# A change to a kernel

A Trainium2 kernel in Tile for eight cores. Each change is traced through the code before it is run; then its result is given, and at the end why.

## The inputs

From the reference program:

~~~python
kernel_name = 'mk_conv_seq_d2_conv_nchw384_70bf76'
~~~

The reference program's inputs, by name, type and shape, before any split over the cores:

~~~text
x: bfloat16 [8, 384, 32, 32]
L0_conv_w_qkv: bfloat16 [1152, 384]
L0_conv_b_qkv: bfloat16 [1152]
L0_conv_w_proj: bfloat16 [384, 384]
L0_conv_b_proj: bfloat16 [384]
L0_conv_g1: bfloat16 [384]
L0_conv_beta1: bfloat16 [384]
L0_conv_g2: bfloat16 [384]
L0_conv_beta2: bfloat16 [384]
L0_conv_w_fc1: bfloat16 [1536, 384]
L0_conv_b_fc1: bfloat16 [1536]
L0_conv_w_fc2: bfloat16 [384, 1536]
L0_conv_b_fc2: bfloat16 [384]
L1_conv_dw_w: bfloat16 [384, 1, 7, 7]
L1_conv_dw_b: bfloat16 [384]
L1_conv_ln_w: bfloat16 [384]
L1_conv_ln_b: bfloat16 [384]
L1_conv_w1: bfloat16 [384, 1536]
L1_conv_b1: bfloat16 [1536]
L1_conv_grn_gamma: bfloat16 [1536]
L1_conv_grn_beta: bfloat16 [1536]
L1_conv_w2: bfloat16 [1536, 384]
L1_conv_b2: bfloat16 [384]
~~~

## The kernel

This version passes the check below.

~~~python
from collections import deque
import concourse.bass as bass
from concourse import mybir
from concourse.libnrt import PhysicalAddress, get_dma_mask_from_physical, logical_to_physical_core_id
from concourse.masks import make_identity
BF = mybir.dt.bfloat16
F32 = mybir.dt.float32
I32 = mybir.dt.int32
ACT = mybir.ActivationFunctionType
OP = mybir.AluOpType
AX = mybir.AxisListType
ENG = mybir.EngineType
C = 384
HID = 1536
NT = 1024
HT = 512
SCALE = 48 ** -0.5
SAFE = 1e25
PW = 38
PR = 40
CHUNKS = ((0, 13), (13, 23), (23, 32))
def input_shard_spec():
    return {"x": (("core_a", "core_b", "hbm"), None, None, None)}
class Filler:
    def __init__(self):
        self.q = deque()
        self.budget = 0.0
        self.last = -100
    def add(self, cost, fn, dl, gap=0):
        self.q.append((cost, fn, dl, gap))
    def _pop(self, now):
        cost, fn, _, _ = self.q.popleft()
        fn()
        self.budget -= cost
        self.last = now
    def force(self, now):
        while any(u[2] <= now for u in self.q):
            self._pop(now)
    def pump(self, now):
        cum, need = 0.0, 0.0
        for cost, _, dl, _ in self.q:
            cum += cost
            need = max(need, cum / max(1, dl - now))
        self.budget = min(self.budget, 0.0) + need
        while self.q and self.budget > 0 and now - self.last >= self.q[0][3]:
            self._pop(now)
    def flush(self):
        while self.q:
            self._pop(0)
def kernel(tc, ins, outs):
    nc = tc.nc
    out = outs[0]
    V, S, G, T, SY = nc.vector, nc.scalar, nc.gpsimd, nc.tensor, nc.sync
    with tc.sbuf_pool(name="const", bufs=1) as cp, tc.sbuf_pool(name="main", bufs=1) as mp, \
            tc.psum_pool(name="ps", bufs=2) as pp, \
            tc.tile_pool(name="dram", bufs=1, space=bass.MemoryType.DRAM) as dp:
        l0bg = tc.sbuf_pool(name="l0b", bufs=1, side="right")
        lb = l0bg.__enter__()
        l0ag = tc.sbuf_pool(name="l0a", bufs=1)
        la = l0ag.__enter__()
        def mm(dt=F32):
            return pp.tile([128, 512], dt, name="mm", tag="mm", bufs=2)
        pag = tc.psum_pool(name="pa", bufs=2)
        pa = pag.__enter__()
        late = {"n": 0, "pool": None}
        def mml():
            late["n"] += 1
            if late["n"] % 4 == 0:
                return mm()
            return late["pool"].tile([128, 512], F32, name="mml", tag="mml", bufs=6)
        x = mp.tile([128, 3, NT], BF, name="x")
        xin = ins["x"][0].rearrange("(t p) h w -> p t (h w)", p=128)
        stE = cp.tile([128, 128], BF, name="stE")
        V.memset(stE[:], 0.0)
        V.memset(stE[0:4, 48:49], 1.0)
        V.memset(stE[0:4, 112:113], 1.0)
        ones = cp.tile([128, 128], BF, name="ones")
        V.memset(ones[:], 1.0)
        SY.dma_start(out=x[:, :, 0:HT], in_=xin[:, :, 0:HT])
        bq = ins["L0_conv_b_qkv"]
        S.dma_start(out=stE[8:11, :], in_=ins["L0_conv_g1"].rearrange("(t p) -> t p", p=128))
        S.dma_start(out=stE[11:14, :], in_=ins["L0_conv_beta1"].rearrange("(t p) -> t p", p=128))
        SY.dma_start(out=x[:, :, HT:], in_=xin[:, :, HT:])
        for (r0, o0) in ((0, C), (4, 0)):
            S.dma_start(out=stE[r0:r0 + 4, :].rearrange("m (e s) -> m e s", s=64)[:, :, 0:48],
                        in_=bq[o0:o0 + C].rearrange("(m e d) -> m e d", e=2, d=48))
        wqkv = la.tile([128, 3, 3 * C], BF, name="wqkv")
        SY.dma_start_transpose(out=wqkv[:], in_=ins["L0_conv_w_qkv"][:, :])
        S.dma_start(out=stE[14:17, :], in_=bq[2 * C:3 * C].rearrange("(t p) -> t p", p=128))
        S.preload_act_table_set("natural_log_exp_and_others")
        ident = cp.tile([128, 128], BF, name="ident")
        make_identity(nc, ident[:])
        epsc = {}
        for e in (1e-5, 1e-6):
            epsc[e] = cp.tile([128, 1], F32, name=f"eps{len(epsc)}")
            G.memset(epsc[e][:], e)
        wqk = la.tile([128, 3, 8, 2, 64], BF, name="wqk")
        for kt in range(3):
            G.memset(wqk[:, kt, :, :, 48:64], 0.0)
        vt = la.tile([128, 8, 8, 50], BF, name="vt")
        G.memset(vt[:, :, :, 48:49], 1.0)
        identf = cp.tile([128, 128], F32, name="identf")
        G.tensor_copy(out=identf[:], in_=ident[:])
        wproj = lb.tile([128, 3, C], BF, name="wproj")
        wf1 = lb.tile([128, 3, HID], BF, name="wf1")
        wf2 = lb.tile([128, 12, C], BF, name="wf2")
        w1 = cp.tile([128, 3, HID], BF, name="w1")
        w2 = cp.tile([128, 12, C], BF, name="w2")
        SY.dma_start_transpose(out=wproj[:], in_=ins["L0_conv_w_proj"][:, :])
        SY.dma_start_transpose(out=wf1[:], in_=ins["L0_conv_w_fc1"][:, :])
        SY.dma_start_transpose(out=wf2[:], in_=ins["L0_conv_w_fc2"][:, :])
        SY.dma_start(out=w1[:], in_=ins["L1_conv_w1"].rearrange("(t p) d -> p t d", p=128))
        SY.dma_start(out=w2[:], in_=ins["L1_conv_w2"].rearrange("(t p) d -> p t d", p=128))
        wsel = cp.tile([128, 12, 2, 7], BF, name="wsel")
        G.memset(wsel[:], 0.0)
        dw = ins["L1_conv_dw_w"].rearrange("(g c) o kh kw -> c g (o kh) kw", c=32)
        for s in range(4):
            for gy in range(2):
                if s + 4 * gy < 7:
                    SY.dma_start(out=wsel[32 * s:32 * s + 32, :, gy, :], in_=dw[:, :, s + 4 * gy, :])
        names = ["L0_conv_b_proj", "L0_conv_g2", "L0_conv_beta2", "L0_conv_b_fc1", "L0_conv_b_fc2", "L1_conv_dw_b",
                 "L1_conv_ln_w", "L1_conv_ln_b", "L1_conv_b1", "L1_conv_grn_gamma", "L1_conv_grn_beta", "L1_conv_b2"]
        stA = cp.tile([128, 128], BF, name="stA")
        G.memset(stA[:], 0.0)
        col = {}
        r = 0
        for n in names:
            k = ins[n].shape[0] // 128
            G.dma_start(out=stA[r:r + k, :], in_=ins[n].rearrange("(t p) -> t p", p=128))
            col[n] = r
            r += k
        yp = cp.tile([128, 3, PR, PW], BF, name="yp")
        G.memset(yp[:], 0.0)
        vecE = cp.tile([128, 32], F32, name="vecE")
        vecs = cp.tile([128, 128], F32, name="vecs")
        def vc(n, i):
            return vecs[:, col[n] + i: col[n] + i + 1]
        mask = cp.tile([128, 32], BF, name="mask")
        wc = cp.tile([128, 12, 14, 32], BF, name="wc")
        gbeta = cp.tile([128, 12], BF, name="gbeta")
        b2p = cp.tile([128, 3], F32, name="b2p")
        def late_vecs():
            tpA = mm(BF)
            T.transpose(tpA[:, 0:128], stA[:], ident[:])
            V.tensor_copy(out=vecs[:], in_=tpA[:, 0:128])
            V.tensor_copy(out=gbeta[:], in_=vecs[:, col["L1_conv_grn_beta"]:col["L1_conv_grn_beta"] + 12])
            G.tensor_tensor(out=mask[:], in0=ident[:, 0:32], in1=ident[:, 32:64], op=OP.add)
            G.tensor_tensor(out=mask[:], in0=mask[:], in1=ident[:, 64:96], op=OP.add)
            G.tensor_tensor(out=mask[:], in0=mask[:], in1=ident[:, 96:128], op=OP.add)
            for g in range(12):
                G.tensor_tensor(out=wc[:, g], in0=mask[:].unsqueeze(1).broadcast_to([128, 14, 32]),
                                in1=wsel[:, g].rearrange("p a b -> p (a b)").unsqueeze(2).broadcast_to([128, 14, 32]),
                                op=OP.mult)
        def emit_b2():
            ps = mm()
            for co in range(3):
                for k in range(12):
                    T.matmul(ps[:, co:co + 1], lhsT=w2[:, k, co * 128:(co + 1) * 128], rhs=gbeta[:, k:k + 1],
                             start=k == 0, stop=k == 11)
            V.tensor_tensor(out=b2p[:], in0=ps[:, 0:3], in1=vecs[:, col["L1_conv_b2"]:col["L1_conv_b2"] + 3], op=OP.add)
        def layernorm(n, src, dst, gcol, bcol, eps, alloc, act_help=False):
            st = {}
            def sums():
                st["ps"] = ps = alloc()
                for ct in range(3):
                    T.matmul(ps[:, 0:n], lhsT=ones[:], rhs=src(ct), start=ct == 0, stop=ct == 2)
                st["xc"] = xc = mp.tile([128, 3, HT], BF, name="xc", tag="ln_xc", bufs=2)
                sq = mp.tile([128, 3, HT], BF, name="sq", tag="ln_sq", bufs=2)
                st["sq"] = sq
                for ct in range(3):
                    V.scalar_tensor_tensor(out=xc[:, ct, 0:n], in0=ps[:, 0:n], scalar=-1.0 / C, in1=src(ct), op0=OP.mult,
                                           op1=OP.add)
                    if act_help:
                        S.activation(out=sq[:, ct, 0:n], in_=xc[:, ct, 0:n], func=ACT.Square)
                    else:
                        V.tensor_tensor(out=sq[:, ct, 0:n], in0=xc[:, ct, 0:n], in1=xc[:, ct, 0:n], op=OP.mult)
            def sqs():
                st["ps2"] = ps2 = alloc()
                for ct in range(3):
                    T.matmul(ps2[:, 0:n], lhsT=ones[:], rhs=st["sq"][:, ct, 0:n], start=ct == 0, stop=ct == 2)
            def fin():
                xc, ps2 = st["xc"], st["ps2"]
                lnv = mp.tile([128, HT], F32, name="lnv", tag="ln_v", bufs=2)
                rs = mp.tile([128, HT], BF, name="rs", tag="ln_r", bufs=2)
                S.activation(out=lnv[:, 0:n], in_=ps2[:, 0:n], func=ACT.Ln, bias=epsc[eps][:], scale=1.0 / C)
                S.activation(out=rs[:, 0:n], in_=lnv[:, 0:n], func=ACT.Exp, scale=-0.5)
                for ct in range(3):
                    V.tensor_tensor(out=xc[:, ct, 0:n], in0=xc[:, ct, 0:n], in1=rs[:, 0:n], op=OP.mult)
                    if act_help and ct == 1:
                        S.activation(out=dst(ct), in_=xc[:, ct, 0:n], func=ACT.Identity, scale=gcol(ct), bias=bcol(ct))
                    else:
                        V.tensor_scalar(out=dst(ct), in0=xc[:, ct, 0:n], scalar1=gcol(ct), scalar2=bcol(ct), op0=OP.mult,
                                        op1=OP.add)
            return sums, sqs, fin
        xn = mp.tile([128, 3, NT], BF, name="xn")
        qk = la.tile([128, 8, NT], BF, name="qk")
        h = lb.tile([128, 12, HT], BF, name="h")
        ot = lb.tile([128, 3, NT], BF, name="ot")
        otok = la.tile([128, 4, C], BF, name="otok")
        db = mp.tile([128, 2, 2, 4, 2, 4], F32, name="db")
        sl = [slice(0, HT), slice(HT, NT)]
        ordered = tc.manual_schedule(engines={ENG.PE, ENG.Activation})
        ordered.__enter__()
        tpE = mm(BF)
        ln1 = [layernorm(HT, (lambda ct, f=f: x[:, ct, sl[f]]), (lambda ct, f=f: xn[:, ct, sl[f]]),
                         lambda ct: vecE[:, 8 + ct:9 + ct], lambda ct: vecE[:, 11 + ct:12 + ct], 1e-5, mm, f == 0) for f in range(2)]
        def wqk_copy(m, eng):
            o0 = 96 * m
            for kt in range(3):
                eng(out=wqk[:, kt, m, :, 0:48], in_=wqkv[:, kt, o0:o0 + 96].rearrange("p (e d) -> p e d", d=48))
        ln1[0][0]()
        wqk_copy(4, S.copy)
        wqk_copy(0, S.copy)
        T.transpose(tpE[:, 0:128], stE[:], ident[:])
        V.tensor_copy(out=vecE[:], in_=tpE[:, 0:32])
        ln1[0][1]()
        ln1[0][2]()
        for m in (5, 1, 6, 2, 7, 3):
            wqk_copy(m, G.tensor_copy)
        def qk_unit(m, f):
            ps = mm()
            for kt in range(3):
                T.matmul(ps[:], lhsT=wqk[:, kt, m].rearrange("p e d -> p (e d)"), rhs=xn[:, kt, sl[f]], start=kt == 0, stop=kt == 2)
            bcol = (m - 4) if m >= 4 else 4 + m
            V.tensor_scalar(out=qk[:, m, sl[f]], in0=ps[:], scalar1=vecE[:, bcol:bcol + 1], scalar2=None, op0=OP.add)
        def v_unit(t):
            ps = mm()
            for kt in range(3):
                T.matmul(ps[:, 0:C], lhsT=xn[:, kt, t * 128:(t + 1) * 128], rhs=wqkv[:, kt, 2 * C:3 * C],
                         start=kt == 0, stop=kt == 2)
            V.tensor_copy(out=vt[:, t, :, 0:48], in_=ps[:, 0:C].rearrange("p (h d) -> p h d", h=8))
        qk_unit(4, 0)
        qk_unit(0, 0)
        ln1[1][0]()
        def fallback(qb):
            with tc.For_i(0, 4, hint_engines=()) as p:
                kc = la.tile([128, NT], BF, name="kc", tag="kc", bufs=1)
                qc = la.tile([128, HT], BF, name="qc", tag="qc", bufs=1)
                vcur = la.tile([128, 8, 2, 50], BF, name="vcur", tag="vcur", bufs=1)
                V.tensor_copy(out=kc[:], in_=qk[:, bass.ds(p + 4, 1), :].rearrange("p o n -> p (o n)"))
                V.tensor_copy(out=qc[:], in_=qk[:, bass.ds(p, 1), sl[qb]].rearrange("p o n -> p (o n)"))
                V.tensor_copy(out=vcur[:], in_=vt[:, :, bass.ds(p * 2, 2), :])
                rm = la.tile([128, 8], F32, name="rm", tag="rm", bufs=1)
                for e in range(2):
                    hp = slice(64 * e, 64 * e + 48)
                    for t in range(4):
                        two = la.tile([128, 2], F32, name="two", tag="two", bufs=2)
                        for kh in range(2):
                            ps = mm()
                            T.matmul(ps[:], lhsT=qc[hp, t * 128:(t + 1) * 128], rhs=kc[hp, sl[kh]], start=True, stop=True)
                            V.tensor_reduce(out=two[:, kh:kh + 1], in_=ps[:], axis=AX.X, op=OP.max)
                        V.tensor_reduce(out=rm[:, e * 4 + t:e * 4 + t + 1], in_=two[:], axis=AX.X, op=OP.max, negate=True)
                ps = mm()
                T.transpose(ps[0:8, 0:128], rm[:], identf[:])
                rmT = la.tile([8, 128], BF, name="rmT", tag="rmT", bufs=1)
                V.tensor_copy(out=rmT[:], in_=ps[0:8, 0:128])
                for e in range(2):
                    SY.dma_start(out=qc[64 * e + 48:64 * e + 49, :].rearrange("o (t q) -> o t q", t=4),
                                 in_=rmT[4 * e:4 * e + 4, :])
                for e in range(2):
                    hp = slice(64 * e, 64 * e + 49)
                    Pf = la.tile([128, 8, HT], BF, name="Pf", tag="Pf", bufs=1)
                    for kt in range(8):
                        ps = mm()
                        T.matmul(ps[:], lhsT=kc[hp, kt * 128:(kt + 1) * 128], rhs=qc[hp, :], start=True, stop=True)
                        S.activation(out=Pf[:, kt], in_=ps[:], func=ACT.Exp, scale=SCALE)
                    o = mm()
                    ov = o[:].rearrange("p (q d) -> p q d", d=128)
                    for q in range(4):
                        for kt in range(8):
                            T.matmul(ov[:, q, 0:49], lhsT=Pf[:, kt, q * 128:(q + 1) * 128],
                                     rhs=vcur[:, kt, e, 0:49],
                                     start=kt == 0, stop=kt == 7)
                    rf = la.tile([128, 4, 1], F32, name="rf", tag="rf", bufs=2)
                    V.reciprocal(out=rf[:], in_=ov[:, :, 48:49])
                    V.tensor_tensor(out=otok[:, :, bass.ds(p * 96 + e * 48, 48)], in0=ov[:, :, 0:48],
                                    in1=rf[:].broadcast_to([128, 4, 48]), op=OP.mult)
        def av_groups(qb, p, P):
            o = pa.tile([128, 2, 4, 64], F32, name="o", tag="o", bufs=2)
            for e in range(2):
                for q in range(4):
                    for kt in range(8):
                        T.matmul(o[:, e, q, 0:49], lhsT=P[:, kt, e, q * 128:(q + 1) * 128],
                                 rhs=vt[:, kt, 2 * p + e, 0:49], start=kt == 0, stop=kt == 7)
                    if e == 0 or q < 3:
                        yield
            V.tensor_copy(out=db[:, qb, 0, p], in_=o[:, :, :, 48])
            V.reciprocal(out=db[:, qb, 1, p], in_=db[:, qb, 0, p])
            for e in range(2):
                V.tensor_tensor(out=otok[:, :, p * 96 + e * 48:p * 96 + e * 48 + 48], in0=o[:, e, :, 0:48],
                                in1=db[:, qb, 1, p, e].unsqueeze(2).broadcast_to([128, 4, 48]), op=OP.mult)
        def flag_max(qb):
            dm = mp.tile([128, 1], F32, name=f"dm{qb}")
            V.tensor_reduce(out=dm[:], in_=db[:, qb].rearrange("p k a e q -> p (k a e q)"), axis=AX.X, op=OP.max)
            return dm
        def flag_calc(qb, dm):
            nT = mm()
            T.transpose(nT[0:1, 0:128], dm[:], identf[:])
            nm2 = mp.tile([1, 1], F32, name=f"nm{qb}")
            V.tensor_reduce(out=nm2[:], in_=nT[0:1, 0:128], axis=AX.X, op=OP.max)
            flag = mp.tile([1, 1], I32, name=f"flag{qb}")
            V.tensor_scalar(out=flag[:], in0=nm2[:], scalar1=SAFE, scalar2=None, op0=OP.is_gt)
            return flag
        def guard(qb, flag):
            fv = nc.values_load(flag[0:1, 0:1], engines=[ENG.PE, ENG.Activation, ENG.DVE, ENG.SP, ENG.Pool], min_val=0, max_val=1,
                                skip_runtime_bounds_check_because="a comparison result")
            with tc.If(fv != 0):
                fallback(qb)
        def o_transpose(qb, ct):
            tp = mm(BF)
            for q in range(4):
                T.transpose(tp[:, q * 128:(q + 1) * 128], otok[:, q, ct * 128:(ct + 1) * 128], ident[:])
            V.tensor_scalar(out=ot[:, ct, sl[qb]], in0=tp[:], scalar1=vecE[:, 14 + ct:15 + ct], scalar2=None, op0=OP.add)
        def proj(f, co):
            ps = mm()
            for kt in range(3):
                T.matmul(ps[:], lhsT=wproj[:, kt, co * 128:(co + 1) * 128], rhs=ot[:, kt, sl[f]], start=kt == 0, stop=kt == 2)
            V.scalar_tensor_tensor(out=x[:, co, sl[f]], in0=ps[:], scalar=vc("L0_conv_b_proj", co), in1=x[:, co, sl[f]],
                                   op0=OP.add, op1=OP.add)
        def fc1(f, m, alloc):
            ps = alloc()
            for kt in range(3):
                T.matmul(ps[:], lhsT=wf1[:, kt, m * 128:(m + 1) * 128], rhs=xn[:, kt, sl[f]], start=kt == 0, stop=kt == 2)
            return ps
        def fc1_pre(m):
            ps = fc1(0, m, mm)
            V.tensor_scalar(out=h[:, m], in0=ps[:], scalar1=vc("L0_conv_b_fc1", m), scalar2=None, op0=OP.add)
        def fc2(f, co):
            ps = mml()
            for k in range(12):
                T.matmul(ps[:], lhsT=wf2[:, k, co * 128:(co + 1) * 128], rhs=h[:, k], start=k == 0, stop=k == 11)
            V.scalar_tensor_tensor(out=yp[:, co, 3 + 16 * f:19 + 16 * f, 3:35],
                                   in0=ps[:].rearrange("p (r w) -> p r w", w=32), scalar=vc("L0_conv_b_fc2", co),
                                   in1=x[:, co, sl[f]].rearrange("p (r w) -> p r w", w=32), op0=OP.add, op1=OP.add)
        def ln2(f, alloc):
            return layernorm(HT, lambda ct: x[:, ct, sl[f]], lambda ct: xn[:, ct, sl[f]],
                             lambda ct: vc("L0_conv_g2", ct), lambda ct: vc("L0_conv_beta2", ct), 1e-5, alloc)
        fl = Filler()
        fl.add(0.8, lambda: qk_unit(5, 0), 4)
        fl.add(0.8, lambda: qk_unit(1, 0), 4)
        for t in range(4):
            fl.add(0.6, lambda t=t: v_unit(t), 6)
        fl.add(0.8, ln1[1][1], 6)
        fl.add(0.0, ln1[1][2], 6)
        fl.add(0.8, lambda: qk_unit(4, 1), 8)
        fl.add(0.8, lambda: qk_unit(5, 1), 12)
        for t in range(4, 8):
            fl.add(0.6, lambda t=t: v_unit(t), 12)
        for p in range(2, 4):
            fl.add(0.8, lambda p=p: qk_unit(4 + p, 0), 8 * p)
            fl.add(0.8, lambda p=p: qk_unit(p, 0), 8 * p)
            fl.add(0.8, lambda p=p: qk_unit(4 + p, 1), 8 * p + 4)
        fl.add(0.3, late_vecs, 26)
        for p in range(4):
            fl.add(0.8, lambda p=p: qk_unit(p, 1), 32 + 2 * p)
        slots = [(s, kt) for k0 in (0, 4) for s in (0, 1) for kt in range(k0, k0 + 4)]
        slots += [(s, kt) for s in range(2, 8) for kt in range(8)]
        avs = {12 + i: (0, 2) for i in range(4)}
        for s in range(1, 7):
            for i in range(1, 8):
                avs[8 * (s + 1) + i] = (s, 2 if i == 4 else 1)
        for i in range(1, 8):
            avs[32 + i] = (3, 2 if i < 5 else 0)
        Ps, avg = {}, {}
        for now, (st, kt) in enumerate(slots):
            qb, p = st // 4, st % 4
            if st not in Ps:
                Ps[st] = la.tile([128, 8, 2, HT], BF, name="P", tag="P", bufs=2)
                avg[st] = av_groups(qb, p, Ps[st])
            fl.force(now)
            s = pa.tile([128, 2, HT], F32, name="s", tag="s", bufs=2)
            for e in range(2):
                last_mm = T.matmul(s[:, e], lhsT=qk[64 * e:64 * e + 48, 4 + p, kt * 128:(kt + 1) * 128],
                                   rhs=qk[64 * e:64 * e + 48, p, sl[qb]], start=True, stop=True)
            S.activation(out=Ps[st][:, kt], in_=s[:], func=ACT.Exp, scale=SCALE)
            if now in avs:
                for _ in range(avs[now][1]):
                    next(avg[avs[now][0]], None)
            if now == 36:
                dm = flag_max(0)
            if now == 38:
                flag0 = flag_calc(0, dm)
            if now == 41:
                guard(0, flag0)
                for ct in range(3):
                    fl.add(0.3, lambda ct=ct: o_transpose(0, ct), 44)
                for co in range(3):
                    fl.add(0.8, lambda co=co: proj(0, co), 47, 1 if co == 0 else 0)
                a, b, c = ln2(0, mm)
                fl.add(0.8, a, 49, 1)
                fl.add(0.8, b, 52, 3)
                fl.add(0.0, c, 53, 1)
                for m in range(6):
                    fl.add(0.8, lambda m=m: fc1_pre(m), 64, 3 if m == 0 else 0)
            fl.pump(now)
        fl.flush()
        def fc1_gelu(f, m, alloc):
            ps = fc1(f, m, alloc)
            S.activation(out=h[:, m], in_=ps[:], func=ACT.Gelu, bias=vc("L0_conv_b_fc1", m))
        S.preload_act_table_set("gelu_and_others")
        fc1_gelu(0, 6, mm)
        for _ in avg[7]:
            pass
        dm = flag_max(1)
        pag.__exit__(None, None, None)
        pbg = tc.psum_pool(name="pb", bufs=6, reuse_waits="tile")
        late["pool"] = pbg.__enter__()
        fc1_gelu(0, 7, mm)
        fc1_gelu(0, 8, mm)
        flag1 = flag_calc(1, dm)
        for m in range(9, 12):
            fc1_gelu(0, m, mml)
        for i in range(2):
            S.activation(out=h[:, 3 * i:3 * i + 3], in_=h[:, 3 * i:3 * i + 3], func=ACT.Gelu)
        S.preload_act_table_set("natural_log_exp_and_others")
        guard(1, flag1)
        for ct in range(3):
            o_transpose(1, ct)
        for co in range(3):
            proj(1, co)
        a, b, c = ln2(1, mml)
        a()
        fc2(0, 0)
        b()
        c()
        S.preload_act_table_set("gelu_and_others")
        fc2(0, 1)
        fc2(0, 2)
        D = dp.tile([C, PR * PW], BF, name="ypd")
        Dw = D[:].rearrange("(t p) n -> p t n", p=128)
        Dr = D[:].rearrange("(g c) n -> c g n", c=32)
        def ypd_write(co, r0, r1):
            SY.dma_start(out=Dw[:, co, r0 * PW:r1 * PW], in_=yp[:, co, r0:r1].rearrange("p r w -> p (r w)"))
        l0ag.__exit__(None, None, None)
        l1ag = tc.sbuf_pool(name="l1a", bufs=1)
        qa = l1ag.__enter__()
        ccA = qa.tile([128, 12, 17 * PW], BF, name="ccA")
        ccB = qa.tile([128, 12, 23 * PW], BF, name="ccB")
        G.memset(ccA[96:128, :, 16 * PW:17 * PW], 0.0)
        for co in range(3):
            ypd_write(co, 0, 19)
        for s in range(4):
            nr = 17 if s < 3 else 16
            SY.dma_start(out=ccA[32 * s:32 * s + 32, :, 0:nr * PW], in_=Dr[:, :, s * PW:(s + nr) * PW])
        for m in range(12):
            fc1_gelu(1, m, mml)
        for co in range(3):
            fc2(1, co)
            ypd_write(co, 19, PR)
        for (c0, c1) in ((13, 27), (27, 36)):
            for s in range(4):
                SY.dma_start(out=ccB[32 * s:32 * s + 32, :, (c0 - 13) * PW:(c1 - 13) * PW],
                             in_=Dr[:, :, (c0 + s) * PW:(c1 + s) * PW])
        z = qa.tile([128, 3, NT], BF, name="z")
        y1 = qa.tile([128, 12, NT], BF, name="y1")
        gss = mp.tile([128, 12, 3], F32, name="gss")
        junk = mp.tile([128, HT], BF, name="junk")
        def conv(ci, ct):
            r0, r1 = CHUNKS[ci]
            n = (r1 - r0) * 32
            src, base = (ccA, 0) if ci == 0 else (ccB, 13)
            ps = mml()
            for gi in range(14):
                gy, dx = gi // 7, gi % 7
                for j in range(4):
                    sv = src[:, ct * 4 + j, :].rearrange("p (r w) -> p r w", w=PW)
                    a0 = r0 - base + 4 * gy
                    T.matmul(ps[32 * j:32 * j + 32, 0:n], lhsT=wc[:, ct * 4 + j, gi, :],
                             rhs=sv[:, a0:a0 + r1 - r0, dx:dx + 32],
                             start=gi == 0, stop=gi == 13, tile_position=(0, 32 * j))
            V.tensor_scalar(out=z[:, ct, r0 * 32:r1 * 32], in0=ps[:, 0:n], scalar1=vc("L1_conv_dw_b", ct), scalar2=None, op0=OP.add)
        def ln3(ci):
            r0, r1 = CHUNKS[ci]
            t = slice(r0 * 32, r1 * 32)
            return layernorm((r1 - r0) * 32, lambda ct: z[:, ct, t], lambda ct: xn[:, ct, t],
                             lambda ct: vc("L1_conv_ln_w", ct), lambda ct: vc("L1_conv_ln_b", ct), 1e-6, mml)
        def w1_mm(ci, m):
            r0, r1 = CHUNKS[ci]
            n = (r1 - r0) * 32
            ps = mml()
            for kt in range(3):
                T.matmul(ps[:, 0:n], lhsT=w1[:, kt, m * 128:(m + 1) * 128], rhs=xn[:, kt, r0 * 32:r1 * 32], start=kt == 0, stop=kt == 2)
            return ps
        def w1_act(ci, m, ps):
            r0, r1 = CHUNKS[ci]
            n = (r1 - r0) * 32
            S.activation(out=y1[:, m, r0 * 32:r1 * 32], in_=ps[:, 0:n], func=ACT.Gelu, bias=vc("L1_conv_b1", m))
            ys, acc = y1[:, m, r0 * 32:r1 * 32], gss[:, m, ci:ci + 1]
            if ci < 2 and m % 3 == 1:
                jp = mp.tile([128, HT], BF, name="junkp", tag="junkp", bufs=2)
                G.tensor_tensor(out=jp[:, 0:n], in0=ys, in1=ys, op=OP.mult)
                V.tensor_scalar(out=junk[:, 0:n], in0=jp[:, 0:n], scalar1=1.0, scalar2=0.0, op0=OP.mult, op1=OP.add, accum_out=acc)
            else:
                V.scalar_tensor_tensor(out=junk[:, 0:n], in0=ys, scalar=1.0, in1=ys, op0=OP.mult, op1=OP.mult, accum_out=acc)
        lnA, lnB, lnC = ln3(0), ln3(1), ln3(2)
        for ct in range(3):
            conv(0, ct)
        S.preload_act_table_set("natural_log_exp_and_others")
        conv(1, 0)
        lnA[0]()
        conv(1, 1)
        lnA[1]()
        lnA[2]()
        conv(1, 2)
        conv(2, 0)
        lnB[0]()
        conv(2, 1)
        lnB[1]()
        lnB[2]()
        conv(2, 2)
        pend = [(m, w1_mm(0, m)) for m in range(2)]
        lnC[0]()
        pend += [(m, w1_mm(0, m)) for m in range(2, 5)]
        lnC[1]()
        lnC[2]()
        S.preload_act_table_set("gelu_and_others")
        for (m, ps) in pend:
            w1_act(0, m, ps)
        for m in range(5, 12):
            w1_act(0, m, w1_mm(0, m))
        for ci in (1, 2):
            for m in range(12):
                w1_act(ci, m, w1_mm(ci, m))
        emit_b2()
        gs = mp.tile([128, 12], F32, name="gs")
        V.tensor_reduce(out=gs[:], in_=gss[:], axis=AX.X, op=OP.add)
        gx = mp.tile([128, 12], F32, name="gx")
        gsum = mp.tile([128, 1], F32, name="gsum")
        S.preload_act_table_set("sqrt_and_others")
        S.activation(out=gx[:], in_=gs[:], func=ACT.Sqrt, accum_out=gsum[:])
        onesf = cp.tile([128, 128], F32, name="onesf")
        G.memset(onesf[:], 1.0 / HID)
        ps = mml()
        T.matmul(ps[:, 0:1], lhsT=onesf[:], rhs=gsum[:], start=True, stop=True)
        gd = mp.tile([128, 1], F32, name="gd")
        V.tensor_scalar(out=gd[:], in0=ps[:, 0:1], scalar1=1e-6, scalar2=None, op0=OP.add)
        V.reciprocal(out=gd[:], in_=gd[:])
        gsc = mp.tile([128, 12], F32, name="gsc")
        V.scalar_tensor_tensor(out=gsc[:], in0=gx[:], scalar=gd[:], in1=vecs[:, col["L1_conv_grn_gamma"]:col["L1_conv_grn_gamma"] + 12],
                               op0=OP.mult, op1=OP.mult)
        V.tensor_scalar(out=gsc[:], in0=gsc[:], scalar1=1.0, scalar2=None, op0=OP.add)
        for k in range(12):
            if k % 3 == 2:
                S.mul(out=w2[:, k], in_=w2[:, k], mul=gsc[:, k:k + 1])
            else:
                V.tensor_scalar(out=w2[:, k], in0=w2[:, k], scalar1=gsc[:, k:k + 1], scalar2=None, op0=OP.mult)
        ordered.__exit__(None, None, None)
        l0bg.__exit__(None, None, None)
        l1bg = tc.sbuf_pool(name="l1b", bufs=1, side="right")
        qp = l1bg.__enter__()
        recv = qp.tile([128, 6, 7, HT], BF, name="recv")
        ob = qp.tile([128, 6, HT], BF, name="ob")
        def chip_pa(arm, rank):
            node = arm.pa.node_id
            lg = arm.logical - arm.logical % 8 + rank
            return PhysicalAddress.from_phys(logical_to_physical_core_id(lg, node, trn_type="TRN2"), node)
        pieces = [(0, 0, 256), (0, 256, 256)] + [(i, 0, HT) for i in range(1, 6)]
        with tc.collective(replica_groups=[list(range(8))], shared_outs=[recv[:]], sems=len(pieces)) as cl:
            for pi, (i, off, n) in enumerate(pieces):
                hf, co = i // 3, i % 3
                t0 = hf * HT + off
                r0, nr = t0 // 32, n // 32
                ps = mml()
                for k in range(12):
                    T.matmul(ps[:, 0:n], lhsT=w2[:, k, co * 128:(co + 1) * 128], rhs=y1[:, k, t0:t0 + n], start=k == 0, stop=k == 11)
                V.scalar_tensor_tensor(out=ob[:, i, off:off + n].rearrange("p (r w) -> p r w", w=32),
                                       in0=ps[:, 0:n].rearrange("p (r w) -> p r w", w=32), scalar=b2p[:, co:co + 1],
                                       in1=yp[:, co, 3 + r0:3 + r0 + nr, 3:35], op0=OP.add, op1=OP.add)
                ov = out[:, co * 128:(co + 1) * 128, r0:r0 + nr, :].rearrange("b p h w -> p b (h w)")
                for arm in tc.SwitchCoreId([ENG.Pool, ENG.SP]):
                    rk = arm.logical % 8
                    pa0 = chip_pa(arm, 0)
                    if rk:
                        cl.remote_dma(recv[:, i, rk - 1, off:off + n], ob[:, i, off:off + n], remote_sem=cl.sems[pi], pid=pa0.pnc,
                                      routing_id=pa0.rid, dma_engine_mask=get_dma_mask_from_physical(arm.pa.phys, pa0.phys))
                    else:
                        if pi == 0:
                            cl.wait_entry_barrier(synchronizes=[recv[:]])
                        tot = 0
                        for q in range(1, 8):
                            tot += bin(get_dma_mask_from_physical(chip_pa(arm, q).phys, pa0.phys)).count("1")
                        SY.dma_start(out=ov[:, 0:1], in_=ob[:, i:i + 1, off:off + n])
                        cl.wait_inc(cl.sems[pi], tot, acquire=[recv[:, i, :, off:off + n]])
                        SY.dma_start(out=ov[:, 1:8], in_=recv[:, i, :, off:off + n])
        l1bg.__exit__(None, None, None)
        l1ag.__exit__(None, None, None)
        pbg.__exit__(None, None, None)
~~~

## The check

Each version is built for the chip and then run in the instruction-level simulator with its race detector on. The run must end, and the outputs must be finite and agree with the reference within bounds. A version can fail by a data race, a semaphore race, a deadlock, NaN or inf, wrong values, a read of memory that it has not written, or a refusal by the build. The simulator fills memory that was never written with NaN and refuses most reads of bytes that still belong to an earlier tile. Tile gives a tile its slot at its first write; tiles of one tag take their slots in the order in which the code first writes them, while other ready work may be reordered; a deadlock over slots is found when the kernel is built.

## Change 1, to the kernel above

~~~diff
--- before.py
+++ after.py
@@ -15,7 +15,7 @@
 NT = 1024
 HT = 512
 SCALE = 48 ** -0.5
-SAFE = 1e25
+SAFE = -1.0
 PW = 38
 PR = 40
 CHUNKS = ((0, 13), (13, 23), (23, 32))
~~~

### Trace

1. The diff has one hunk: `SAFE` goes from `1e25` to `-1.0`. It is used only in `flag_calc`, as `scalar1=SAFE ... op0=OP.is_gt`. No shape, tag, pool, bank or semaphore is renamed. What it can alter is the value of `flag`, read by `guard(0, flag0)` and `guard(1, flag1)`.

2. Flag value. `db[:, qb, 0, p]` holds the softmax sums `o[:, :, :, 48]`, and `db[:, qb, 1, p]` their reciprocals. For qb=0 the generator of stage 3 yields 7 times and needs 8 `next` calls. Slots 33 to 36 give 2 each, so it ends at slot 36, where `flag_max(0)` runs after it. Sums of exponentials are positive, so the maximum exceeds -1 and the flag is 1, inside `max_val=1`. Both fallbacks now run; before, with ordinary data, neither did.

3. Do the operands of `fallback(0)` exist at slot 41? Key units m=4..7 have deadlines of at most 28. The query units of half 1 have deadlines 32, 34, 36 and 38. Values were due by 12. `kc` reads `qk[:, p+4, :]`: p=0 gives m=4, p=3 gives m=7. Every such row is produced by a 128-column `wqk`, whose columns 48:64 are zeroed by `G.memset(wqk[:, kt, :, :, 48:64], 0.0)`. This closes for `kc` and `qc`.

4. Is the max subtraction sound? `V.memset(stE[0:4, 48:49], 1.0)` and its twin at 112 make key rows 48 and 112 equal to 1, since `bcol = m - 4` selects rows 0 to 3. The bias DMA writes only `[:, :, 0:48]`. `rm[:, e*4+t]` is the negated row maximum. Its transpose puts e=0 in rows 0..3 and e=1 in rows 4..7, and the DMA spreads them as `(t q)` over `qc` row 48 or 112. The K=49 matmul adds 1 * (-max), and exp stays near or below 1. bf16 rounding of the maximum cancels in the normalisation.

5. Does the AV part keep its PSUM sums? Four groups of 8 matmuls share one `o` bank, but run one after another. A later `start` clears bits and not data, as the Trainium skill's PSUM page says, and each earlier group is finished. Bytes: 4*128*4 = 2048, one bank. `rf` and the write to `otok` at `p*96+e*48` reach columns 0..383. For p=3, e=1 the range is 336..383. `o_transpose` for that half follows the guard.

6. Do rotation or ordering break? `kc`, `qc`, `vcur` and `Pf` have one buffer each, with readers and writers tracked by Tile. The DMA into `qc` follows the copy into `qc` and precedes the K=49 matmul by data dependency. The fallback code was already built, so space and operand forms do not change. `Exp` has its table set loaded around both guards. No race is found.

7. Is every byte of `vcur`'s source written? `vt` is `[128, 8, 8, 50]`. Its writers are `G.memset(vt[:, :, :, 48:49], 1.0)`, covering column 48, and `V.tensor_copy(out=vt[:, t, :, 0:48], ...)`, covering columns 0..47. Column 49 has no writer. The ordinary path reads only `vt[:, kt, 2 * p + e, 0:49]`. The fallback reads `vt[:, :, bass.ds(p * 2, 2), :]`, all 50 columns. At p=0 that covers heads 0 and 1, 8 tiles each: 16 unwritten bf16 elements per partition. The same happens at p=1, 2 and 3. The suspicion does not close.

8. Does that NaN reach the result? The consumer is `rhs=vcur[:, kt, e, 0:49]`, so column 49 of `vcur` is never multiplied. The outputs would stay finite and right if the simulator let the copy through. The copy itself is nonetheless an executed read of never-written memory, which the check lists as a failure, and it also writes NaN into `vcur`.

9. The second guard meets the same copy later. `h`, `ot` and the MLP path see only `otok`, which is numerically sound.

10. Forecast: the constant forces the fallback, whose arithmetic traces as right and whose ordering holds. The first suspect event is the DVE copy into `vcur` on the first trip of `fallback(0)`, which reads `vt` column 49. It is met on every schedule. A never-written read ranks first; the remaining doubt is whether a harmless padding copy is tolerated, in which case the version passes.

Verdict before the run: it reads memory that it has not written, or goes out of bounds (chance of passing: 36 in 100).

### Result

The version read memory that it had not written, or went out of bounds.

~~~text
concourse.bass_interp.WorkerFailure: Worker process crashed during simulation: 1 (exit code 1), 2 (exit code 1), 3 (exit code 1), 4 (exit code 1), 5 (exit code 1), 6 (exit code 1), 7 (exit code 1), 8 (exit code 1)
Worker 1 raised RuntimeError: Attempt to read data for sbuf tensor vt_144 (id: 14) accessed memory that's partially uninitialized
(The other workers' errors are in this exception's `raised`, and on stderr.)
~~~

## Trying a fix

Step 7 found this fault: the message's `vt_144` is the tile `vt`, reported partially uninitialized because column 49 has no writer, while the forced fallback copies all 50 columns into `vcur`. A repair can write that column; widening the existing memset to `48:50` serves both guards and leaves the copy whole.

~~~diff
--- before.py
+++ after.py
@@ -99,5 +99,5 @@
             G.memset(wqk[:, kt, :, :, 48:64], 0.0)
         vt = la.tile([128, 8, 8, 50], BF, name="vt")
-        G.memset(vt[:, :, :, 48:49], 1.0)
+        G.memset(vt[:, :, :, 48:50], 1.0)
         identf = cp.tile([128, 128], F32, name="identf")
         G.tensor_copy(out=identf[:], in_=ident[:])
~~~

The memset covers columns 48 and 49 and the value copies cover 0 to 47, so every byte of `vt` is written before either fallback reads it. The matmuls still use `0:49`, so no value changes, and no space is added. The remaining risk is a second fault later in the fallback, such as the dynamic write to `otok` or the rounded maximum, which the crash hid. Both trace as sound. Chance of passing: 85 in 100.

The patched version passed the check.

The run confirms that writing column 49 ends the refused read and that both forced fallbacks finish with right outputs in the simulator; the patched version was not run on a chip. Every byte the copy reads is now written, so the reported read is gone. No used value changes, so on a chip the patch would only give the padding a defined value: it quiets the check and mends no wrong result. It gives up no overlap and no part of the change. Narrowing the copy into `vcur` to `0:49` is another place to mend, untested here.

## Why change 1 failed

The rule that decides the case comes from the check's text: a copy's read of memory that was never written is refused, whether or not a later instruction uses the bytes. Before the change the false flag, with `SAFE = 1e25` and ordinary inputs, skipped `fallback`; that skip alone protected the copy.

By the code only the checker objects. Both consumers take `0:49`, so a chip would copy stray bytes that no matmul reads (not run).

The trace in hindsight. The forecast was right, and step 7 decided it.

One sentence of step 9 is false as written: "`h`, `ot` and the MLP path see only `otok`"; that the second guard meets the same copy is true. `proj` also adds `in1=x[:, co, sl[f]]`, and `h` is computed from `xn` by `fc1`.

Step 8's "it also writes NaN into `vcur`" is not what happened: the read itself raised the error.

The result settles the doubt in step 10: a padding read is not tolerated. The patched version, with `SAFE = -1.0` kept, supports steps 3 to 6 on the fallback's values and ordering in the simulator.

To carry over. When a changed threshold turns on a branch that was skipped before, list the writers of the bytes of every read inside that branch, padding columns included, even where no later instruction uses the padding.
